# A change to a kernel

A Trainium2 kernel in raw Bass. Each change is traced through the code before it is run; then its result is given, and at the end why.

## The inputs

From the reference program:

~~~python
kernel_name = 'mk_adaln_ffn_d2_seqx_r8_d9a4bb'
~~~

The reference program's inputs, by name, type and shape:

~~~text
x: float32 [16, 128, 128]
itok_B_0_8: int32 [16]
itok_B_0_15: int32 [16]
L0_cond_W1: float32 [10, 128, 32]
L0_cond_b1: float32 [10, 32]
L0_cond_W2: float32 [10, 32, 128]
L0_cond_b2: float32 [10, 128]
L0_cond_gamma: float32 [10, 128]
L0_cond_beta: float32 [10, 128]
L0_ffn_wqkv: float32 [2, 128, 1536]
L0_ffn_q_scale: float32 [2, 64]
L0_ffn_k_scale: float32 [2, 64]
L0_ffn_wo: float32 [2, 512, 128]
L0_ffn_ln_g: float32 [2, 128]
L0_ffn_ln_b: float32 [2, 128]
L0_ffn_w1: float32 [2, 128, 682]
L0_ffn_b1: float32 [2, 682]
L0_ffn_w2: float32 [2, 341, 128]
L0_ffn_b2: float32 [2, 128]
L1_cond_weights: float32 [16, 128, 128]
L1_cond_b: float32 [16, 128]
L1_ffn_W_fc: float32 [512, 128]
L1_ffn_ln_w: float32 [512]
L1_ffn_ln_b: float32 [512]
L1_ffn_W_proj: float32 [128, 512]
~~~

## The kernel

This version passes the check below. Parts that the changes do not touch are left out, as marked.

~~~python
from contextlib import ExitStack
import numpy as np
import concourse.bass as bass
from concourse import mybir
F32 = mybir.dt.float32
BF16 = mybir.dt.bfloat16
I32 = mybir.dt.int32
F32R = mybir.dt.float32r
ACT = mybir.ActivationFunctionType
ALU = mybir.AluOpType
AX = mybir.AxisListType
P = 128
SEQS, TOK, DIM = 16, 128, 128
HALF = DIM // 2
HEADS, HD = 8, 64
INNER = HEADS * HD
DEPTH = 2
HID = int(DIM * 4 * 2 / 3)
NCH = 3
CH = -(-HID // NCH)
# ... lines 21 to 26 stand in the diff
SKEW = 130
WINDOW = 64
QK_SCALE = 8.0
LN_EPS = 1e-5
# ... lines 31 to 33 left out
class Chain:
    def __init__(self, eng, sem, base):
        self.eng, self.sem, self.base, self.n = eng, sem, base, 0
    def add(self, instruction):
        instruction.then_inc(self.sem, 1)
        self.n += 1
    def wait(self):
        self.eng.wait_ge(self.sem, self.base + self.n)
def rsqrt(vec, chain, x, y, t):
    chain.add(vec.tensor_scalar(y.bitcast(I32), x.bitcast(I32), -0.5, RSQRT_MAGIC, ALU.mult, ALU.add))
    for _ in range(NEWTON):
        chain.wait()
        chain.add(vec.tensor_tensor(t, y, y, ALU.mult))
        chain.wait()
        chain.add(vec.scalar_tensor_tensor(out=t, in0=t, scalar=-0.5, in1=x, op0=ALU.mult, op1=ALU.mult))
        chain.wait()
        chain.add(vec.scalar_tensor_tensor(out=y, in0=t, scalar=1.5, in1=y, op0=ALU.add, op1=ALU.mult))
    chain.wait()
# ... lines 52 to 56 left out
def at_least(eng, sem, value):
    if not isinstance(value, int) or value > 0:
        eng.wait_ge(sem, value)
class Memory:
    def __init__(self, nc, ctx):
        def sb(name, shape, dt=F32):
            return ctx.enter_context(nc.sbuf_tensor(name, shape, dt))
        self.bank = ctx.enter_context(nc.psum_tensor("bank", [P, 8, 512], F32))
        self.ident = sb("ident", [P, P])
        self.ident16 = sb("ident16", [P, P], BF16)
        self.mask16 = sb("mask16", [P, 4, TOK], BF16)
        self.mask = sb("mask", [P, TOK])
        self.rope = sb("rope", [P, 2, 2, HD])
        self.ones = sb("ones", [P, P])
        self.x_in = sb("x_in", [P, SEQS, DIM])
        self.xT = sb("xT", [P, SEQS, TOK])
# ... lines 73 to 92 stand in the diff
        self.w1 = sb("w1", [P, DEPTH, 2 * HID])
        self.w1s = [sb(f"w1_{k}", [P, DEPTH, 2 * HID], F32R) for k in ("hi", "lo")]
        self.w2 = sb("w2", [CH, DEPTH, NCH, DIM])
        self.b1 = sb("b1", [CH, DEPTH, 2 * NCH])
        self.b1eff = sb("b1eff", [CH, DEPTH, 2 * NCH])
        self.cols = sb("cols", [P, 3, DEPTH])
        self.qks = sb("qks", [P, DEPTH, 2, HD])
        self.tab = sb("tab", [P, DEPTH, 2, 2, HD])
        self.wf = sb("wf", [P, 2, FC])
        self.wneg = sb("wneg", [P, 2, FC])
        self.wfT = sb("wfT", [P, FC])
        self.wpT = sb("wpT", [P, FC // P, DIM])
# ... lines 105 to 220 stand in the diff
            for k in range(2):
                chain.add(vec.tensor_scalar(m.wneg[:, k, :], m.wf[:, k, :], -1.0, m.thr[:, k:k + 1],
                                            ALU.mult, ALU.is_gt))
            chain.wait()
            for k in range(2):
# ... lines 226 to 368 stand in the diff
        front_staged, value_staged, qk_mm, v_mm, v_sb = (
            sem(s) for s in ("front_staged", "value_staged", "qk_mm", "v_mm", "v_sb"))
        square_sb, rope_k, norm_ready, rotated, turn_mm, turned_sb = (
            sem(s) for s in ("square_sb", "rope_k", "norm_ready", "rotated", "turn_mm", "turned_sb"))
# ... lines 373 to 380 stand in the diff
        v = sb("v", [P, INNER])
        sq = sb("sq", [P, 2 * HEADS, HD])
        ta = sb("ta", [P, 2 * HEADS, HD])
# ... lines 384 to 391 left out
        scale = sb("scale", [P, 2, 4])
# ... lines 393 to 397 left out
        pT = sb("pT", [P, HEADS, TOK])
        oT = sb("oT", [P, 4, TOK])
        QK, PV, PS, PT, PO = 0, 2, 3, 5, 7
# ... lines 401 to 406 stand in the diff
            for i in range(-2, 2):
                step(i, True, i >= -1, i >= 0, i >= 1)
            with eng.Fori(2, SEQS - 3) as i:
# ... lines 410 to 413 left out
        def _(pe):
            def step(i, front, middle, current, back):
                if back:
                    at_least(pe, turned_sb, min(i + 1, SEQS) if isinstance(i, int) else i + 1)
                    for half in range(2):
                        pe.wait_ge(prob_ok, 2 * i - 1 + half)
# ... lines 420 to 519 left out
        def _(pool):
            def step(i, front, middle, current, back):
                if middle:
                    pool.wait_ge(norm_ready, i + 2)
                    pool.wait_ge(pool_steps, 2 * i + 4)
                    pool.tensor_tensor(rot[:, HEADS:, :], rot[:, HEADS:, :],
                                       inv[:, HEADS:].unsqueeze(2).broadcast_to([P, HEADS, HD]), ALU.mult).then_inc(rotated, 1)
                if current:
                    for half in range(2):
                        pool.wait_ge(inv_ready, 2 * i + 1 + half)
                        heads = slice(4 * half, 4 * half + 4)
                        pool.tensor_tensor(prob[:, heads, :], prob[:, heads, :],
                                           tinv[:, heads].unsqueeze(2).broadcast_to([P, 4, TOK]), ALU.mult)\
                            .then_inc(prob_ok, 1)
                if front:
                    pool.wait_ge(rope_k, i + 3)
                    at_least(pool, turn_mm, i + 2)
                    for k in range(2):
                        pool.tensor_tensor(rot[:, :, k * 32:k * 32 + 32], ta[:, :, k * 32:k * 32 + 32],
                                           tb[:, :, 32 - k * 32:64 - k * 32], ALU.add).then_inc(pool_steps, 1)
            steps(pool, step)
# ... lines 541 to 647 left out
def gated_ffn(nc, m, layer):
    with ExitStack() as ctx:
        sem = lambda name: ctx.enter_context(nc.semaphore(f"{name}{layer}"))
        sb = lambda name, shape: ctx.enter_context(nc.sbuf_tensor(f"{name}{layer}", shape, F32))
        staged, rows_mm, rows_sb, turn_mm, turn_sb, turn_lo, up_mm, gelu_sb, gate_sb, down_mm, res_ok, steps_sem = (
            sem(s) for s in ("f_staged", "f_rows_mm", "f_rows_sb", "f_turn_mm", "f_turn_sb", "f_turn_lo", "f_up_mm",
                             "f_gelu_sb", "f_gate_sb", "f_down_mm", "f_res_ok", "f_steps"))
# ... lines 655 to 659 left out
        stats = sb("f_stats", [P, GSEQ, 6])
        mv = sb("f_mv", [P, GSEQ, 2])
        ve = sb("f_ve", [P, GSEQ])
        rstd = sb("f_rstd", [P, GSEQ])
        tmp = sb("f_tmp", [P, GSEQ])
        PR, PT, PU, PD = 0, 1, 2, 6
        block = ctx.enter_context(nc.Block())
# ... lines 667 to 705 left out
        def _(act):
            def step(g, norm, products):
                if products:
                    for c, (_, n) in enumerate(CHUNKS):
                        act.wait_ge(up_mm, NCH * g + c + 1)
                        at_least(act, gate_sb, NCH * g + c - 1)
                        act.activation(gelu[0:n, c % 2, :], m.bank[0:n, PU + 2 * (c % 2) + 1, :], ACT.Gelu,
                                       bias=m.b1eff[0:n, layer, NCH + c:NCH + c + 1]).then_inc(gelu_sb, 1)
                if norm:
                    act.wait_ge(turn_mm, g + 2)
                    at_least(act, up_mm, NCH * (g + 1))
                    act.copy(hT[0][:, :], m.bank[:, PT, :]).then_inc(turn_sb, 1)
            steps(act, step)
        @block.vector
        def _(dve):
            vec = nc.vector
            def step(g, norm, products):
# ... lines 723 to 741 left out
                if norm:
                    dve.wait_ge(turn_sb, g + 2)
                    vec.tensor_tensor(hT[1][:, :], m.bank[:, PT, :], hT[0][:, :].bitcast(F32), ALU.subtract)\
                        .then_inc(turn_lo, 1)
                if products:
                    dve.wait_ge(down_mm, g + 1)
                    for k in range(2):
                        rows = slice(k * HALF, (k + 1) * HALF)
                        r = m.res[rows, bass.ds(g * GSEQ, GSEQ), k:k + TOK]
                        last = vec.scalar_tensor_tensor(
                            out=r, in0=m.bank[rows, PD, :].rearrange("p (s t) -> p s t", s=GSEQ),
                            scalar=m.cols[rows, 2, layer:layer + 1], in1=r, op0=ALU.add, op1=ALU.add)
                    last.then_inc(res_ok, 1)
            steps(dve, step)
def ternary_mlp(nc, m, a, out):
# ... lines 757 to 764 stand in the diff
        cT = sb("l_cT", [P, GSEQ, TOK])
        gl = sb("l_gl", [P, GSEQ, FC])
        gT = sb("l_gT", [P, FC // P, GTOK])
        oT = sb("l_oT", [P, GTOK])
        o = sb("l_o", [P, 2, GTOK])
        stats = sb("l_stats", [P, GSEQ, 6])
        mv = sb("l_mv", [P, GSEQ, 2])
        ve = sb("l_ve", [P, GSEQ])
        rstd = sb("l_rstd", [P, GSEQ])
        tmp = sb("l_tmp", [P, GSEQ])
        PC, PF, PT, PP, PB = 0, 1, 3, 5, 6
# ... lines 776 to 792 stand in the diff
            sp.wait_ge(stored, 16 * GROUPS)
        @block.tensor
# ... lines 795 to 804 stand in the diff
                pe.wait_ge(cond_sb, g + 1)
                for j in range(GSEQ):
                    at_least(pe, gelu_sb, GSEQ * g + j - 1)
                    pe.matmul(m.bank[:, PF + j % 2, :], cT[:, j, :], m.wfT[:, :], start=True, stop=True)\
                        .then_inc(fc_mm, 1)
            def turn(g):
                pe.wait_ge(norm_ok, g + 1)
                for c in range(FC // P):
                    at_least(pe, turn_sb, 4 * g + c - 1)
                    for j in range(GSEQ):
                        mm = pe.transpose(m.bank[:, PT + c % 2, j * P:(j + 1) * P], gl[:, j, c * P:(c + 1) * P],
                                          m.ident[:, :])
                    mm.then_inc(turn_mm, 1)
# ... lines 818 to 840 left out
        def _(act):
            def gelu(g):
                at_least(act, turn_mm, 4 * g)
                for j in range(GSEQ):
                    act.wait_ge(fc_mm, GSEQ * g + j + 1)
                    act.activation(gl[:, j, :], m.bank[:, PF + j % 2, :], ACT.Gelu).then_inc(gelu_sb, 1)
            def scaled(g):
                for c in range(FC // P):
                    act.wait_ge(turn_mm, 4 * g + c + 1)
                    if c == 0:
                        at_least(act, proj_mm, g)
                    act.activation(gT[:, c, :], m.bank[:, PT + c % 2, :], ACT.Identity,
                                   scale=m.ln1[:, 0, c:c + 1], bias=m.ln1[:, 1, c:c + 1]).then_inc(turn_sb, 1)
            gelu(0)
            for g in range(GROUPS):
                scaled(g)
                if g + 1 < GROUPS:
                    gelu(g + 1)
                act.wait_ge(back_mm, g + 1)
                at_least(act, stored, 16 * (g - 1))
                act.copy(o[:, g % 2, :], m.bank[:, PB, :]).then_inc(back_sb, 1)
        @block.vector
        def _(dve):
            vec = nc.vector
            def x1(g):
                for k in range(2):
                    rows = slice(k * HALF, (k + 1) * HALF)
                    s = slice(GSEQ * g, GSEQ * (g + 1))
                    last = vec.tensor_tensor(m.x1T[rows, s, :], m.res[rows, s, k:k + TOK], m.xT[rows, s, :], ALU.add)
                last.then_inc(x1_ok, 1)
            def bias(g):
# ... lines 872 to 878 stand in the diff
                chain = Chain(dve, steps_sem, g * LN_STEPS)
                layernorm_stats(vec, chain, gl, stats, mv, ve, rstd, tmp, FC)
                for j in range(GSEQ):
                    last = vec.tensor_scalar(gl[:, j, :], gl[:, j, :], mv[:, j, 0:1], rstd[:, j:j + 1],
                                             ALU.subtract, ALU.mult)
                last.then_inc(norm_ok, 1)
# ... lines 885 to 888 left out
            for g in range(GROUPS):
# ... lines 890 to 893 left out
                dve.wait_ge(proj_mm, g + 1)
                at_least(dve, back_mm, g)
                vec.tensor_tensor(oT[:, :], m.bank[:, PP, :],
                                  m.x1T[:, GSEQ * g:GSEQ * (g + 1), :].rearrange("p s t -> p (s t)"), ALU.add)\
                    .then_inc(sum_ok, 1)
                if g + 1 < GROUPS:
                    norm(g + 1)
# ... lines 901 to 910 stand in the diff
    i, j = np.arange(TOK)[:, None], np.arange(TOK)[None, :]
    masked = (i < j) | (i > j + WINDOW)
    mask = np.where(masked, -1e30, 0.0).astype(np.float32)
    half = np.arange(0, HD, 2, dtype=np.float32)
# ... lines 915 to 922 left out
    sin = sin * np.where(np.arange(HD) < HD // 2, 1.0, -1.0)
    rope = np.stack([np.stack([cos * xpos, cos / xpos], 1), np.stack([sin * xpos, sin / xpos], 1)], 1)
    return {
# ... lines 926 to 944 stand in the diff
        "W_fc": x["L1_ffn_W_fc"], "W_proj": x["L1_ffn_W_proj"], "ln_w": x["L1_ffn_ln_w"], "ln_b": x["L1_ffn_ln_b"],
    }
    arrays |= shape_constants()
# ... lines 948 to 957 left out
~~~

## The check

Each version is built for the chip and then run in the instruction-level simulator with its race detector on. The run must end, and the outputs must be finite and agree with the reference within bounds. A version can fail by a data race, a semaphore race, a deadlock, NaN or inf, wrong values, a read of memory that it has not written, or a refusal by the build. The simulator fills memory that was never written with NaN and refuses most reads of bytes that still belong to an earlier tile.

## Change 1, to the kernel above

~~~diff
--- before.py
+++ after.py
@@ -21,6 +21,7 @@
 CHUNKS = [(c * CH, min(CH, HID - c * CH)) for c in range(NCH)]
 ADIM = 32
 FC = 512
+W2_AT, GAMMA_AT, BETA_AT, B1_AT, COND = ADIM, ADIM + DIM, ADIM + DIM + 1, ADIM + DIM + 2, ADIM + DIM + 3
 GSEQ = 4
 GROUPS = SEQS // GSEQ
 GTOK = GSEQ * TOK
@@ -73,20 +74,8 @@
         self.res = sb("res", [P, SEQS, SKEW])
         self.x1T = sb("x1T", [P, SEQS, TOK])
         self.idx = sb("idx", [1, 2, SEQS], I32)
-        self.id8 = sb("id8", [10, SEQS], I32)
-        self.id15 = sb("id15", [16, SEQS], I32)
-        self.hot8 = sb("hot8", [10, SEQS])
-        self.hot15 = sb("hot15", [16, SEQS])
-        self.part = sb("part", [16, 1])
-        self.rows8 = sb("rows8", [10, ADIM + 2 * DIM])
-        self.rows15 = sb("rows15", [16, DIM])
-        self.b1T = sb("b1T", [ADIM, SEQS])
-        self.gammaT = sb("gammaT", [P, SEQS])
-        self.betaT = sb("betaT", [P, SEQS])
-        self.bcT = sb("bcT", [P, SEQS])
-        self.cw1 = sb("cw1", [P, GSEQ, ADIM])
-        self.cw2 = sb("cw2", [ADIM + 1, SEQS, DIM])
-        self.cwc = sb("cwc", [P, GSEQ, DIM])
+        self.cond = sb("cond", [P, SEQS, COND])
+        self.cwc = sb("cwc", [P, SEQS, DIM + 1])
         self.wqkv = sb("wqkv", [P, DEPTH, 3 * INNER])
         self.wqkv2 = [sb(f"wqkv_{k}", [P, DEPTH, 3 * INNER], F32R) for k in ("hi", "lo")]
         self.wo = sb("wo", [P, DEPTH, INNER // P, DIM])
@@ -105,116 +94,212 @@
         self.ln1 = sb("ln1", [P, 2, FC // P])
         self.absum = sb("absum", [P, 2])
         self.thr = sb("thr", [P, 2])
-def prepare(nc, m, a):
+def prepare_and_adapt(nc, m, a):
     with ExitStack() as ctx:
         sem = lambda name: ctx.enter_context(nc.semaphore(name))
-        x_loaded, const_loaded, cond_loaded, l1_loaded, l0_loaded = (
-            sem(s) for s in ("x_loaded", "const_loaded", "cond_loaded", "l1_loaded", "l0_loaded"))
-        filled, hot_ready, cond_mm, sums, sum_all = (
-            sem(s) for s in ("filled", "hot_ready", "cond_mm", "sums", "sum_all"))
-        steps, ternary, turned, b1_mm, split = (sem(s) for s in ("steps", "ternary", "turned", "b1_mm", "split"))
+        sb = lambda name, shape: ctx.enter_context(nc.sbuf_tensor(name, shape, F32))
+        idx_loaded, const_loaded, table_loaded, tern_loaded, qkv_loaded, w1_loaded, rest_loaded = (
+            sem(s) for s in ("idx_loaded", "const_loaded", "table_loaded", "tern_loaded", "qkv_loaded",
+                             "w1_loaded", "rest_loaded"))
+        x_loaded = [sem(f"x_loaded{g}") for g in range(GROUPS)]
+        cond_loaded = [[sem(f"cond_loaded{g}_{q}") for q in ("sp", "pool")] for g in range(GROUPS)]
+        filled, one_row, sums, sum_all, ternary, turned, b1_mm, split, scaled, w1_hi, prep_steps = (
+            sem(s) for s in ("filled", "one_row", "sums", "sum_all", "ternary", "turned", "b1_mm", "split", "scaled",
+                             "w1_hi", "prep_steps"))
+        xt_mm, xt_sb, h1_mm, h1_sb, ad_mm, sum_sb, xn_sb, xn_mm, res_sb, stat_steps = (
+            sem(s) for s in ("xt_mm", "xt_sb", "h1_mm", "h1_sb", "ad_mm", "sum_sb", "xn_sb", "xn_mm", "res_sb",
+                             "stat_steps"))
+        h1 = sb("h1", [ADIM + 1, 2, GSEQ, TOK])
+        xr = sb("xr", [P, SEQS, DIM])
+        stats = sb("c_stats", [P, SEQS, 6])
+        mv = sb("c_mv", [P, SEQS, 2])
+        ve = sb("c_ve", [P, SEQS])
+        rstd = sb("c_rstd", [P, SEQS])
+        tmp = sb("c_tmp", [P, SEQS])
+        PX, PH, PA, PN = 0, 2, 4, 6
         block = ctx.enter_context(nc.Block())
+        def load_cond(eng, g, j):
+            s = GSEQ * g + j
+            lang = eng.value_load(m.idx[0:1, 0, s:s + 1], min_val=0, max_val=9)
+            eng.dma_start(m.cond[:, s:s + 1, :], a["cond"][bass.ds(lang, 1), :, :].rearrange("o p n -> p o n"))\
+                .then_inc(cond_loaded[g][j // 2], 16)
+        def to_residual(scale_bias, g):
+            for j in range(GSEQ):
+                s = GSEQ * g + j
+                for k in range(2):
+                    rows = slice(k * HALF, (k + 1) * HALF)
+                    last = scale_bias(m.res[rows, s, k:k + TOK], m.bank[rows, PN + g % 2, j * P:(j + 1) * P],
+                                      m.cond[rows, s, GAMMA_AT:GAMMA_AT + 1], m.cond[rows, s, BETA_AT:BETA_AT + 1])
+            return last
         @block.sync
         def _(sp):
-            sp.dma_start(m.idx[:, 0, :], a["id8"].rearrange("(o s) -> o s", o=1)).then_inc(cond_loaded, 16)
-            sp.dma_start(m.idx[:, 1, :], a["id15"].rearrange("(o s) -> o s", o=1)).then_inc(cond_loaded, 16)
-            sp.dma_start(m.id8[:, :], a["id8"].partition_broadcast(10)).then_inc(cond_loaded, 16)
-            sp.dma_start(m.id15[:, :], a["id15"].partition_broadcast(16)).then_inc(cond_loaded, 16)
-            sp.dma_start(m.rows8[:, :], a["rows8"]).then_inc(cond_loaded, 16)
-            sp.dma_start(m.rows15[:, :], a["rows15"]).then_inc(cond_loaded, 16)
-            sp.dma_start(m.part[:, :], a["part"]).then_inc(cond_loaded, 16)
-            sp.dma_start(m.x_in[:, :, :], a["x"].rearrange("s t d -> t s d")).then_inc(x_loaded, 16)
-            sp.dma_start(m.wqkv[:, :, :], a["wqkv"].rearrange("l p n -> p l n")).then_inc(l0_loaded, 16)
-            sp.dma_start(m.w1[:, :, :], a["w1"].rearrange("l p n -> p l n")).then_inc(l0_loaded, 16)
-            sp.dma_start(m.wo[:, :, :, :], a["wo"].rearrange("l (c p) n -> p l c n", p=P)).then_inc(l0_loaded, 16)
+            sp.dma_start(m.idx[:, :, :], a["idx"].rearrange("k (o s) -> o k s", o=1)).then_inc(idx_loaded, 16)
+            sp.dma_start(m.ident[:, :], a["ident"]).then_inc(const_loaded, 16)
+            sp.wait_ge(idx_loaded, 16)
+            for g in range(GROUPS):
+                for j in range(2):
+                    load_cond(sp, g, j)
+            sp.dma_start(m.wqkv[:, :, :], a["wqkv"].rearrange("l p n -> p l n")).then_inc(qkv_loaded, 16)
+            for dst, name in ((m.mask[:, :], "mask"), (m.rope[:, :, :, :], "rope")):
+                sp.dma_start(dst, a[name]).then_inc(table_loaded, 16)
+            sp.dma_start(m.qks[:, :, :, :].rearrange("p l t d -> p (l t d)"),
+                         a["qks"].partition_broadcast(P)).then_inc(table_loaded, 16)
+            sp.dma_start(m.w1[:, :, :], a["w1"].rearrange("l p n -> p l n")).then_inc(w1_loaded, 16)
+            for k, name in enumerate(("ln_g0", "ln_b0", "b2")):
+                sp.dma_start(m.cols[:, k, :], a[name].rearrange("l p -> p l"),
+                             allow_slow_non_contiguous=True).then_inc(w1_loaded, 16)
             for c, (at, n) in enumerate(CHUNKS):
-                sp.dma_start(m.w2[0:n, :, c, :], a["w2"][:, at:at + n, :].rearrange("l p n -> p l n"))\
-                    .then_inc(l0_loaded, 16)
                 for half in range(2):
                     sp.dma_start(m.b1[0:n, :, half * NCH + c],
                                  a["b1"][:, half * HID + at:half * HID + at + n].rearrange("l p -> p l"),
-                                 allow_slow_non_contiguous=True).then_inc(l0_loaded, 16)
-            sp.wait_ge(x_loaded, 16)
-            sp.wait_ge(l0_loaded, 16 * (3 + 3 * NCH))
-        @block.scalar
-        def _(act):
-            for dst, name in ((m.ident[:, :], "ident"), (m.mask[:, :], "mask"),
-                              (m.rope[:, :, :, :], "rope")):
-                act.dma_start(dst, a[name]).then_inc(const_loaded, 16)
-            act.dma_start(m.wf[:, 0, :].rearrange("p (c n) -> p c n", c=4),
-                          a["W_fc"].rearrange("(c p) n -> p c n", p=P)).then_inc(l1_loaded, 16)
-            act.dma_start(m.wf[:, 1, :], a["W_proj"]).then_inc(l1_loaded, 16)
+                                 allow_slow_non_contiguous=True).then_inc(w1_loaded, 16)
+            sp.dma_start(m.wo[:, :, :, :], a["wo"].rearrange("l (c p) n -> p l c n", p=P)).then_inc(rest_loaded, 16)
+            for c, (at, n) in enumerate(CHUNKS):
+                sp.dma_start(m.w2[0:n, :, c, :], a["w2"][:, at:at + n, :].rearrange("l p n -> p l n"))\
+                    .then_inc(rest_loaded, 16)
             for k, name in enumerate(("ln_w", "ln_b")):
-                act.dma_start(m.ln1[:, k, :], a[name].rearrange("(c p) -> p c", p=P),
-                              allow_slow_non_contiguous=True).then_inc(l1_loaded, 16)
-            for k, name in enumerate(("ln_g0", "ln_b0", "b2")):
-                act.dma_start(m.cols[:, k, :], a[name].rearrange("l p -> p l"),
-                              allow_slow_non_contiguous=True).then_inc(const_loaded, 16)
-            act.dma_start(m.qks[:, :, :, :].rearrange("p l t d -> p (l t d)"),
-                          a["qks"].partition_broadcast(P)).then_inc(const_loaded, 16)
-            act.wait_ge(const_loaded, 16 * 7)
-            act.wait_ge(l1_loaded, 16 * 4)
+                sp.dma_start(m.ln1[:, k, :], a[name].rearrange("(c p) -> p c", p=P),
+                             allow_slow_non_contiguous=True).then_inc(rest_loaded, 16)
+            sp.wait_ge(rest_loaded, 16 * (3 + NCH))
         @block.gpsimd
         def _(pool):
             pool.memset(m.ones[:, :], 1.0).then_inc(filled, 1)
-            pool.memset(m.res[:, :, :], 0.0).then_inc(filled, 1)
-            pool.wait_ge(l0_loaded, 16 * (3 + 3 * NCH))
+            pool.wait_ge(idx_loaded, 16)
+            for g in range(GROUPS):
+                for j in range(2, GSEQ):
+                    load_cond(pool, g, j)
+                if g == 0:
+                    pool.wait_ge(filled, 1)
+                    pool.memset(m.res[:, :, :], 0.0).then_inc(filled, 1)
             for layer in range(DEPTH):
-                pool.tensor_copy(m.wqkv2[0][:, layer, :], m.wqkv[:, layer, :]).then_inc(split, 1)
                 pool.wait_ge(split, layer + 1)
                 pool.tensor_tensor(m.wqkv2[1][:, layer, :], m.wqkv[:, layer, :],
                                    m.wqkv2[0][:, layer, :].bitcast(F32), ALU.subtract)
         @block.tensor
         def _(pe):
-            pe.wait_ge(hot_ready, 2)
-            pe.matmul(m.bank[0:ADIM, 0, 0:SEQS], m.rows8[:, 0:ADIM], m.hot8[:, :], start=True, stop=True)
-            pe.matmul(m.bank[:, 1, 0:SEQS], m.rows8[:, ADIM:ADIM + DIM], m.hot8[:, :], start=True, stop=True)
-            pe.matmul(m.bank[:, 2, 0:SEQS], m.rows8[:, ADIM + DIM:], m.hot8[:, :], start=True, stop=True)
-            pe.matmul(m.bank[:, 3, 0:SEQS], m.rows15[:, :], m.hot15[:, :], start=True, stop=True)\
-                .then_inc(cond_mm, 1)
+            def turn_x(g):
+                pe.wait_ge(x_loaded[g], 16)
+                at_least(pe, xt_sb, g - 1)
+                for j in range(GSEQ):
+                    mm = pe.transpose(m.bank[:, PX + g % 2, j * P:(j + 1) * P], m.x_in[:, GSEQ * g + j, :],
+                                      m.ident[:, :])
+                mm.then_inc(xt_mm, 1)
+            def down_project(g):
+                pe.wait_ge(xt_sb, g + 1)
+                for loaded in cond_loaded[g]:
+                    pe.wait_ge(loaded, 16 * GSEQ // 2)
+                at_least(pe, h1_sb, g - 1)
+                for j in range(GSEQ):
+                    mm = pe.matmul(m.bank[0:ADIM, PH + g % 2, j * P:(j + 1) * P], m.cond[:, GSEQ * g + j, 0:ADIM],
+                                   m.xT[:, GSEQ * g + j, :], start=True, stop=True)
+                mm.then_inc(h1_mm, 1)
+            def up_project(g):
+                pe.wait_ge(h1_sb, g + 1)
+                at_least(pe, sum_sb, g - 1)
+                for j in range(GSEQ):
+                    mm = pe.matmul(m.bank[:, PA + g % 2, j * P:(j + 1) * P], h1[:, g % 2, j, :],
+                                   m.cond[0:ADIM + 1, GSEQ * g + j, W2_AT:W2_AT + DIM], start=True, stop=True)
+                mm.then_inc(ad_mm, 1)
+            def turn_back(g):
+                pe.wait_ge(xn_sb, g + 1)
+                at_least(pe, res_sb, g - 1)
+                for j in range(GSEQ):
+                    mm = pe.transpose(m.bank[:, PN + g % 2, j * P:(j + 1) * P], xr[:, GSEQ * g + j, :],
+                                      m.ident[:, :])
+                mm.then_inc(xn_mm, 1)
+            pe.wait_ge(const_loaded, 16)
+            turn_x(0)
+            turn_x(1)
             pe.wait_ge(filled, 1)
             pe.wait_ge(sums, 2)
-            pe.matmul(m.bank[:, 4, 0:2], m.ones[:, :], m.absum[:, :], start=True, stop=True).then_inc(sum_all, 1)
-            pe.wait_ge(l0_loaded, 16 * (3 + 3 * NCH))
-            pe.wait_ge(const_loaded, 16 * 7)
+            pe.matmul(m.bank[:, PN, 0:2], m.ones[:, :], m.absum[:, :], start=True, stop=True).then_inc(sum_all, 1)
+            down_project(0)
+            turn_x(2)
+            down_project(1)
+            pe.wait_ge(one_row, 1)
+            up_project(0)
+            turn_x(3)
+            down_project(2)
+            up_project(1)
+            down_project(3)
+            up_project(2)
+            up_project(3)
+            pe.wait_ge(ternary, 1)
+            for k in range(2):
+                for c in range(4):
+                    mm = pe.transpose(m.bank[:, PX + k, c * P:(c + 1) * P], m.wf[:, k, c * P:(c + 1) * P],
+                                      m.ident[:, :])
+            mm.then_inc(turned, 1)
+            turn_back(0)
+            turn_back(1)
+            pe.wait_ge(w1_loaded, 16 * (4 + 2 * NCH))
             for layer in range(DEPTH):
                 for k in range(2 * NCH):
                     at, n = CHUNKS[k % NCH]
                     at += (k // NCH) * HID
-                    mm = pe.matmul(m.bank[0:n, 5, layer * 2 * NCH + k:layer * 2 * NCH + k + 1],
+                    mm = pe.matmul(m.bank[0:n, PH, layer * 2 * NCH + k:layer * 2 * NCH + k + 1],
                                    m.w1[:, layer, at:at + n], m.cols[:, 1, layer:layer + 1],
                                    start=True, stop=True)
             mm.then_inc(b1_mm, 1)
-            pe.wait_ge(ternary, 1)
-            for c in range(4):
-                pe.transpose(m.bank[:, 6, c * P:(c + 1) * P], m.wf[:, 0, c * P:(c + 1) * P], m.ident[:, :])
-            for c in range(4):
-                mm = pe.transpose(m.bank[:, 7, c * P:(c + 1) * P], m.wf[:, 1, c * P:(c + 1) * P], m.ident[:, :])
-            mm.then_inc(turned, 1)
+            turn_back(2)
+            turn_back(3)
+        @block.scalar
+        def _(act):
+            for g in range(GROUPS):
+                act.dma_start(m.x_in[:, GSEQ * g:GSEQ * (g + 1), :],
+                              a["x"][GSEQ * g:GSEQ * (g + 1), :, :].rearrange("s t d -> t s d"))\
+                    .then_inc(x_loaded[g], 16)
+            act.dma_start(m.wf[:, 0, :].rearrange("p (c n) -> p c n", c=4),
+                          a["W_fc"].rearrange("(c p) n -> p c n", p=P)).then_inc(tern_loaded, 16)
+            act.dma_start(m.wf[:, 1, :], a["W_proj"]).then_inc(tern_loaded, 16)
+            def copy_x(g):
+                act.wait_ge(xt_mm, g + 1)
+                act.copy(m.xT[:, GSEQ * g:GSEQ * (g + 1), :].rearrange("p s t -> p (s t)"),
+                         m.bank[:, PX + g % 2, :]).then_inc(xt_sb, 1)
+            def relu(g):
+                act.wait_ge(h1_mm, g + 1)
+                at_least(act, ad_mm, g - 1)
+                for j in range(GSEQ):
+                    last = act.activation(h1[0:ADIM, g % 2, j, :], m.bank[0:ADIM, PH + g % 2, j * P:(j + 1) * P],
+                                          ACT.Relu, bias=m.cond[0:ADIM, GSEQ * g + j, B1_AT:B1_AT + 1])
+                last.then_inc(h1_sb, 1)
+            def residual_of(g):
+                act.wait_ge(xn_mm, g + 1)
+                to_residual(lambda dst, src, gamma, beta: act.activation(dst, src, ACT.Identity, scale=gamma,
+                                                                         bias=beta), g).then_inc(res_sb, 1)
+            copy_x(0)
+            copy_x(1)
+            relu(0)
+            copy_x(2)
+            relu(1)
+            copy_x(3)
+            relu(2)
+            relu(3)
+            act.wait_ge(qkv_loaded, 16)
+            for layer in range(DEPTH):
+                act.copy(m.wqkv2[0][:, layer, :], m.wqkv[:, layer, :]).then_inc(split, 1)
+            act.wait_ge(turned, 1)
+            act.copy(m.wfT[:, :], m.bank[:, PX, :])
+            act.copy(m.wpT[:, :, :].rearrange("p c n -> p (c n)"), m.bank[:, PX + 1, :])
+            act.wait_ge(filled, 2)
+            residual_of(0)
+            act.wait_ge(res_sb, 2)
+            residual_of(2)
+            for layer in range(DEPTH):
+                act.wait_ge(scaled, layer + 1)
+                act.copy(m.w1s[0][:, layer, :], m.w1[:, layer, :]).then_inc(w1_hi, 1)
         @block.vector
         def _(dve):
             vec = nc.vector
-            chain = Chain(dve, steps, 0)
-            dve.wait_ge(cond_loaded, 16 * 7)
-            vec.tensor_scalar(m.hot8[:, :], m.id8[:, :], m.part[0:10, :], None, ALU.is_equal).then_inc(hot_ready, 1)
-            vec.tensor_scalar(m.hot15[:, :], m.id15[:, :], m.part[:, :], None, ALU.is_equal).then_inc(hot_ready, 1)
-            dve.wait_ge(cond_mm, 1)
-            vec.tensor_copy(m.b1T[:, :], m.bank[0:ADIM, 0, 0:SEQS])
-            vec.tensor_copy(m.gammaT[:, :], m.bank[:, 1, 0:SEQS])
-            vec.tensor_copy(m.betaT[:, :], m.bank[:, 2, 0:SEQS])
-            vec.tensor_copy(m.bcT[:, :], m.bank[:, 3, 0:SEQS])
-            dve.wait_ge(const_loaded, 16 * 7)
-            vec.tensor_copy(m.ident16[:, :], m.ident[:, :])
-            vec.tensor_copy(m.mask16[:, :, :], m.mask[:, :].unsqueeze(1).broadcast_to([P, 4, TOK]))
-            for layer in range(DEPTH):
-                for k in range(2):
-                    vec.tensor_tensor(m.tab[:, layer, k, :, :], m.rope[:, k, :, :], m.qks[:, layer, :, :], ALU.mult)
-            dve.wait_ge(l1_loaded, 16 * 4)
+            chain = Chain(dve, prep_steps, 0)
+            vec.memset(h1[ADIM:ADIM + 1, :, :, :], 1.0).then_inc(one_row, 1)
+            dve.wait_ge(tern_loaded, 16 * 2)
             for k in range(2):
                 vec.tensor_reduce(m.absum[:, k:k + 1], m.wf[:, k, :], AX.X, ALU.add, apply_absolute_value=True)\
                     .then_inc(sums, 1)
             dve.wait_ge(sum_all, 1)
-            chain.add(vec.tensor_scalar(m.thr[:, :], m.bank[:, 4, 0:2], 1.0 / (FC * DIM), 1e-6, ALU.mult, ALU.add))
+            chain.add(vec.tensor_scalar(m.thr[:, :], m.bank[:, PN, 0:2], 1.0 / (FC * DIM), 1e-6,
+                                        ALU.mult, ALU.add))
             chain.wait()
             chain.add(vec.tensor_scalar(m.thr[:, :], m.thr[:, :], 0.5, None, ALU.mult))
             chain.wait()
@@ -226,143 +311,80 @@
                 last = vec.scalar_tensor_tensor(out=m.wf[:, k, :], in0=m.wf[:, k, :], scalar=m.thr[:, k:k + 1],
                                                 in1=m.wneg[:, k, :], op0=ALU.is_gt, op1=ALU.subtract)
             last.then_inc(ternary, 1)
+            norm_chain = Chain(dve, stat_steps, 0)
+            def add_adapter(g):
+                dve.wait_ge(ad_mm, g + 1)
+                s = slice(GSEQ * g, GSEQ * (g + 1))
+                vec.tensor_tensor(xr[:, s, :].rearrange("p s t -> p (s t)"), m.bank[:, PA + g % 2, :],
+                                  m.x_in[:, s, :].rearrange("p s t -> p (s t)"), ALU.add).then_inc(sum_sb, 1)
+                dve.wait_ge(sum_sb, g + 1)
+                row_stats(vec, norm_chain, xr[:, s, :], stats[:, s, :])
+            def normalise(g):
+                s = slice(GSEQ * g, GSEQ * (g + 2))
+                inverse_deviation(vec, norm_chain, stats[:, s, :], mv[:, s, :], ve[:, s], rstd[:, s], tmp[:, s],
+                                  DIM)
+                for h in (g, g + 1):
+                    for t in range(GSEQ * h, GSEQ * (h + 1)):
+                        last = vec.tensor_scalar(xr[:, t, :], xr[:, t, :], mv[:, t, 0:1], rstd[:, t:t + 1],
+                                                 ALU.subtract, ALU.mult)
+                    last.then_inc(xn_sb, 1)
+            def residual_of(g):
+                dve.wait_ge(xn_mm, g + 1)
+                dve.wait_ge(res_sb, g)
+                to_residual(lambda dst, src, gamma, beta: vec.tensor_scalar(dst, src, gamma, beta,
+                                                                            ALU.mult, ALU.add), g)\
+                    .then_inc(res_sb, 1)
+            add_adapter(0)
+            add_adapter(1)
+            normalise(0)
+            add_adapter(2)
+            add_adapter(3)
+            normalise(2)
+            dve.wait_ge(const_loaded, 16)
+            dve.wait_ge(table_loaded, 16 * 3)
+            vec.tensor_copy(m.ident16[:, :], m.ident[:, :])
+            vec.tensor_copy(m.mask16[:, :, :], m.mask[:, :].unsqueeze(1).broadcast_to([P, 4, TOK]))
+            for layer in range(DEPTH):
+                for k in range(2):
+                    vec.tensor_tensor(m.tab[:, layer, k, :, :], m.rope[:, k, :, :], m.qks[:, layer, :, :], ALU.mult)
+            residual_of(1)
             dve.wait_ge(b1_mm, 1)
             for layer in range(DEPTH):
+                vec.tensor_scalar(m.w1[:, layer, :], m.w1[:, layer, :], m.cols[:, 0, layer:layer + 1],
+                                  None, ALU.mult).then_inc(scaled, 1)
                 for k in range(2 * NCH):
                     n = CHUNKS[k % NCH][1]
                     vec.tensor_tensor(m.b1eff[0:n, layer, k:k + 1],
-                                      m.bank[0:n, 5, layer * 2 * NCH + k:layer * 2 * NCH + k + 1],
+                                      m.bank[0:n, PH, layer * 2 * NCH + k:layer * 2 * NCH + k + 1],
                                       m.b1[0:n, layer, k:k + 1], ALU.add)
-                chain.add(vec.tensor_scalar(m.w1[:, layer, :], m.w1[:, layer, :], m.cols[:, 0, layer:layer + 1],
-                                            None, ALU.mult))
-                chain.wait()
-                chain.add(vec.tensor_copy(m.w1s[0][:, layer, :], m.w1[:, layer, :]))
-                chain.wait()
+            residual_of(3)
+            for layer in range(DEPTH):
+                dve.wait_ge(w1_hi, layer + 1)
                 vec.tensor_tensor(m.w1s[1][:, layer, :], m.w1[:, layer, :], m.w1s[0][:, layer, :].bitcast(F32),
                                   ALU.subtract)
-            dve.wait_ge(turned, 1)
-            vec.tensor_copy(m.wfT[:, :], m.bank[:, 6, :])
-            vec.tensor_copy(m.wpT[:, :, :].rearrange("p c n -> p (c n)"), m.bank[:, 7, :])
-def conditioned_adapter(nc, m, a):
-    with ExitStack() as ctx:
-        sem = lambda name: ctx.enter_context(nc.semaphore(name))
-        sb = lambda name, shape: ctx.enter_context(nc.sbuf_tensor(name, shape, F32))
-        w_loaded, w2_loaded, xt_mm, xt_sb, h1_mm, h1_sb = (
-            sem(s) for s in ("w_loaded", "w2_loaded", "xt_mm", "xt_sb", "h1_mm", "h1_sb"))
-        ad_mm, xn_sb, xn_mm, res_sb, steps, one_row, sum_sb = (
-            sem(s) for s in ("ad_mm", "xn_sb", "xn_mm", "res_sb", "cond_steps", "one_row", "sum_sb"))
-        h1 = sb("h1", [ADIM + 1, GSEQ, TOK])
-        xr = sb("xr", [P, GSEQ, DIM])
-        xn = sb("xn", [P, GSEQ, DIM])
-        stats = sb("c_stats", [P, GSEQ, 6])
-        mv = sb("c_mv", [P, GSEQ, 2])
-        ve = sb("c_ve", [P, GSEQ])
-        rstd = sb("c_rstd", [P, GSEQ])
-        tmp = sb("c_tmp", [P, GSEQ])
-        PX, PH, PA, PN = 0, 1, 2, 3
-        block = ctx.enter_context(nc.Block())
-        @block.sync
-        def _(sp):
-            with sp.Fori(0, SEQS) as s:
-                lang = sp.value_load(m.idx[0:1, 0, bass.ds(s, 1)], min_val=0, max_val=9)
-                sp.dma_start(m.cw2[:, bass.ds(s, 1), :],
-                             a["cw2"][bass.ds(lang, 1), :, :].rearrange("o p n -> p o n")).then_inc(w2_loaded, 16)
-            sp.wait_ge(w2_loaded, 16 * SEQS)
-        @block.gpsimd
-        def _(pool):
-            pool.memset(h1[ADIM:ADIM + 1, :, :], 1.0).then_inc(one_row, 1)
-        @block.tensor
-        def _(pe):
-            pe.wait_ge(one_row, 1)
-            for g in range(GROUPS):
-                at_least(pe, xt_sb, g)
-                for j in range(GSEQ):
-                    mm = pe.transpose(m.bank[:, PX, j * P:(j + 1) * P], m.x_in[:, GSEQ * g + j, :], m.ident[:, :])
-                mm.then_inc(xt_mm, 1)
-                pe.wait_ge(xt_sb, g + 1)
-                pe.wait_ge(w_loaded, 16 * GSEQ * (g + 1))
-                at_least(pe, h1_sb, g)
-                for j in range(GSEQ):
-                    mm = pe.matmul(m.bank[0:ADIM, PH, j * P:(j + 1) * P], m.cw1[:, j, :],
-                                   m.xT[:, GSEQ * g + j, :], start=True, stop=True)
-                mm.then_inc(h1_mm, 1)
-                pe.wait_ge(h1_sb, g + 1)
-                if g == 0:
-                    pe.wait_ge(w2_loaded, 16 * SEQS)
-                at_least(pe, sum_sb, g)
-                for j in range(GSEQ):
-                    mm = pe.matmul(m.bank[:, PA, j * P:(j + 1) * P], h1[:, j, :],
-                                   m.cw2[:, GSEQ * g + j, :], start=True, stop=True)
-                mm.then_inc(ad_mm, 1)
-                pe.wait_ge(xn_sb, g + 1)
-                at_least(pe, res_sb, g)
-                for j in range(GSEQ):
-                    mm = pe.transpose(m.bank[:, PN, j * P:(j + 1) * P], xn[:, j, :], m.ident[:, :])
-                mm.then_inc(xn_mm, 1)
-        @block.scalar
-        def _(act):
-            for g in range(GROUPS):
-                at_least(act, h1_mm, g)
-                for j in range(GSEQ):
-                    lang = act.value_load(m.idx[0:1, 0, GSEQ * g + j:GSEQ * g + j + 1], min_val=0, max_val=9)
-                    act.dma_start(m.cw1[:, j:j + 1, :],
-                                  a["cw1"][bass.ds(lang, 1), :, :].rearrange("o p n -> p o n"))\
-                        .then_inc(w_loaded, 16)
-                act.wait_ge(xt_mm, g + 1)
-                act.copy(m.xT[:, GSEQ * g:GSEQ * (g + 1), :].rearrange("p s t -> p (s t)"), m.bank[:, PX, :])\
-                    .then_inc(xt_sb, 1)
-                act.wait_ge(h1_mm, g + 1)
-                at_least(act, ad_mm, g)
-                for j in range(GSEQ):
-                    s = GSEQ * g + j
-                    last = act.activation(h1[0:ADIM, j, :], m.bank[0:ADIM, PH, j * P:(j + 1) * P], ACT.Relu,
-                                          bias=m.b1T[:, s:s + 1])
-                last.then_inc(h1_sb, 1)
-            act.wait_ge(w_loaded, 16 * SEQS)
-        @block.vector
-        def _(dve):
-            vec = nc.vector
-            chain = Chain(dve, steps, 0)
-            for g in range(GROUPS):
-                dve.wait_ge(ad_mm, g + 1)
-                vec.tensor_tensor(xr[:, :, :].rearrange("p s t -> p (s t)"), m.bank[:, PA, :],
-                                  m.x_in[:, GSEQ * g:GSEQ * (g + 1), :].rearrange("p s t -> p (s t)"), ALU.add)\
-                    .then_inc(sum_sb, 1)
-                dve.wait_ge(sum_sb, g + 1)
-                layernorm_stats(vec, chain, xr, stats, mv, ve, rstd, tmp, DIM)
-                at_least(dve, xn_mm, g)
-                for j in range(GSEQ):
-                    last = vec.tensor_scalar(xn[:, j, :], xr[:, j, :], mv[:, j, 0:1], rstd[:, j:j + 1],
-                                             ALU.subtract, ALU.mult)
-                last.then_inc(xn_sb, 1)
-                dve.wait_ge(xn_mm, g + 1)
-                for j in range(GSEQ):
-                    s = GSEQ * g + j
-                    for k in range(2):
-                        rows = slice(k * HALF, (k + 1) * HALF)
-                        last = vec.tensor_scalar(m.res[rows, s, k:k + TOK], m.bank[rows, PN, j * P:(j + 1) * P],
-                                                 m.gammaT[rows, s:s + 1], m.betaT[rows, s:s + 1],
-                                                 ALU.mult, ALU.add)
-                last.then_inc(res_sb, 1)
-def layernorm_stats(vec, chain, rows, stats, mv, ve, rstd, tmp, width):
-    for j in range(GSEQ):
+def row_stats(vec, chain, rows, stats):
+    for j in range(rows.shape[1]):
         chain.add(vec.bn_stats(stats[:, j, :], rows[:, j, :]))
+def inverse_deviation(vec, chain, stats, mv, ve, rstd, tmp, width):
     chain.wait()
     (me, qe), (mo, qo) = ((stats[:, :, 3 * k + 1], stats[:, :, 3 * k + 2]) for k in range(2))
-    chain.add(vec.tensor_tensor(mv[:, :, 0], me, mo, ALU.add))
-    chain.add(vec.tensor_tensor(tmp[:, :], me, mo, ALU.subtract))
-    chain.add(vec.tensor_tensor(ve[:, :], qe, qo, ALU.add))
+    mean = mv[:, :, 0]
+    chain.add(vec.tensor_tensor(mean, me, mo, ALU.add))
+    chain.add(vec.tensor_tensor(tmp, me, mo, ALU.subtract))
+    chain.add(vec.tensor_tensor(ve, qe, qo, ALU.add))
     chain.wait()
-    chain.add(vec.tensor_scalar(mv[:, :, 0], mv[:, :, 0], 0.5, None, ALU.mult))
-    chain.add(vec.scalar_tensor_tensor(out=tmp[:, :], in0=tmp[:, :], scalar=0.25, in1=tmp[:, :],
-                                       op0=ALU.mult, op1=ALU.mult))
-    chain.add(vec.tensor_scalar(ve[:, :], ve[:, :], 1.0 / width, LN_EPS, ALU.mult, ALU.add))
+    chain.add(vec.tensor_scalar(mean, mean, 0.5, None, ALU.mult))
+    chain.add(vec.scalar_tensor_tensor(out=tmp, in0=tmp, scalar=0.25, in1=tmp, op0=ALU.mult, op1=ALU.mult))
+    chain.add(vec.tensor_scalar(ve, ve, 1.0 / width, LN_EPS, ALU.mult, ALU.add))
     chain.wait()
-    chain.add(vec.tensor_tensor(ve[:, :], ve[:, :], tmp[:, :], ALU.add))
+    chain.add(vec.tensor_tensor(ve, ve, tmp, ALU.add))
     chain.wait()
-    rsqrt(vec, chain, ve[:, :], rstd[:, :], tmp[:, :])
+    rsqrt(vec, chain, ve, rstd, tmp)
+def layernorm_stats(vec, chain, rows, stats, mv, ve, rstd, tmp, width):
+    row_stats(vec, chain, rows, stats)
+    inverse_deviation(vec, chain, stats, mv, ve[:, :], rstd[:, :], tmp[:, :], width)
 LN_STEPS = GSEQ + 7 + RSQRT_OPS
-def attention(nc, m, layer):
+def attention(nc, m, a, layer):
     with ExitStack() as ctx:
         sem = lambda name: ctx.enter_context(nc.semaphore(f"{name}{layer}"))
         sb = lambda name, shape: ctx.enter_context(nc.sbuf_tensor(f"{name}{layer}", shape, F32))
@@ -373,8 +395,8 @@
         score_mm, shift_ready, prob_sb, inv_ready, prob_ok, probT_mm, probT_sb = (
             sem(s) for s in ("score_mm", "shift_ready", "prob_sb", "inv_ready", "prob_ok", "probT_mm",
                              "probT_sb"))
-        out_mm, out_sb, y_mm, res_ok, max_steps, pool_steps, value_hi, front_hi = (
-            sem(s) for s in ("out_mm", "out_sb", "y_mm", "res_ok", "max_steps", "pool_steps",
+        map_loaded, out_mm, out_sb, y_mm, res_ok, max_steps, pool_steps, value_hi, front_hi = (
+            sem(s) for s in ("map_loaded", "out_mm", "out_sb", "y_mm", "res_ok", "max_steps", "pool_steps",
                              "value_hi", "front_hi"))
         hf, hv = ([ctx.enter_context(nc.sbuf_tensor(f"{name}_{k}{layer}", [P, TOK], F32R)) for k in ("hi", "lo")]
                   for name in ("hf", "hv"))
@@ -401,6 +423,15 @@
         norm_n = 2 + 3 * NEWTON
         norm_step = [sem(f"norm_step{k}_") for k in range(norm_n)]
         block = ctx.enter_context(nc.Block())
+        @block.sync
+        def _(sp):
+            if layer == 0:
+                with sp.Fori(0, SEQS) as s:
+                    subject = sp.value_load(m.idx[0:1, 1, bass.ds(s, 1)], min_val=0, max_val=15)
+                    sp.dma_start(m.cwc[:, bass.ds(s, 1), :],
+                                 a["cwc"][bass.ds(subject, 1), :, :].rearrange("o p n -> p o n"))\
+                        .then_inc(map_loaded, 16)
+                sp.wait_ge(map_loaded, 16 * SEQS)
         def residual(s):
             return m.res[:, bass.ds(s, 1), 0:TOK].rearrange("p o t -> p (o t)")
         def steps(eng, step):
@@ -757,8 +788,8 @@
     with ExitStack() as ctx:
         sem = lambda name: ctx.enter_context(nc.semaphore(name))
         sb = lambda name, shape: ctx.enter_context(nc.sbuf_tensor(name, shape, F32))
-        w_loaded, x1_ok, cond_mm, cond_sb, fc_mm, gelu_sb, norm_ok, turn_mm, turn_sb = (
-            sem(s) for s in ("l_w_loaded", "l_x1_ok", "l_cond_mm", "l_cond_sb", "l_fc_mm", "l_gelu_sb",
+        x1_ok, cond_mm, cond_sb, fc_mm, gelu_sb, norm_ok, turn_mm, turn_sb = (
+            sem(s) for s in ("l_x1_ok", "l_cond_mm", "l_cond_sb", "l_fc_mm", "l_gelu_sb",
                              "l_norm_ok", "l_turn_mm", "l_turn_sb"))
         proj_mm, sum_ok, back_mm, back_sb, stored, steps_sem = (
             sem(s) for s in ("l_proj_mm", "l_sum_ok", "l_back_mm", "l_back_sb", "l_stored", "l_steps"))
@@ -776,17 +807,7 @@
         block = ctx.enter_context(nc.Block())
         @block.sync
         def _(sp):
-            def load(g):
-                for j in range(GSEQ):
-                    subject = sp.value_load(m.idx[0:1, 1, GSEQ * g + j:GSEQ * g + j + 1], min_val=0, max_val=15)
-                    sp.dma_start(m.cwc[:, j:j + 1, :],
-                                 a["cwc"][bass.ds(subject, 1), :, :].rearrange("o p n -> p o n"))\
-                        .then_inc(w_loaded, 16)
-            load(0)
             for g in range(GROUPS):
-                if g + 1 < GROUPS:
-                    sp.wait_ge(cond_mm, g + 1)
-                    load(g + 1)
                 sp.wait_ge(back_sb, g + 1)
                 sp.dma_start(out[GSEQ * g:GSEQ * (g + 1), :, :].rearrange("s t d -> t s d"),
                              o[:, g % 2, :].rearrange("p (s d) -> p s d", s=GSEQ)).then_inc(stored, 16)
@@ -795,10 +816,9 @@
         def _(pe):
             def up(g):
                 pe.wait_ge(x1_ok, g + 1)
-                pe.wait_ge(w_loaded, 16 * GSEQ * (g + 1))
                 at_least(pe, cond_sb, g)
                 for j in range(GSEQ):
-                    mm = pe.matmul(m.bank[:, PC, j * P:(j + 1) * P], m.cwc[:, j, :], m.x1T[:, GSEQ * g + j, :],
+                    mm = pe.matmul(m.bank[:, PC, j * P:(j + 1) * P], m.cwc[:, GSEQ * g + j, 0:DIM], m.x1T[:, GSEQ * g + j, :],
                                    start=True, stop=True)
                 mm.then_inc(cond_mm, 1)
             def fc(g):
@@ -872,7 +892,7 @@
                 dve.wait_ge(cond_mm, g + 1)
                 at_least(dve, fc_mm, GSEQ * g)
                 vec.tensor_tensor(cT[:, :, :], m.bank[:, PC, :].rearrange("p (s t) -> p s t", s=GSEQ),
-                                  m.bcT[:, GSEQ * g:GSEQ * (g + 1)].unsqueeze(2).broadcast_to([P, GSEQ, TOK]),
+                                  m.cwc[:, GSEQ * g:GSEQ * (g + 1), DIM:DIM + 1].broadcast_to([P, GSEQ, TOK]),
                                   ALU.add).then_inc(cond_sb, 1)
             def norm(g):
                 dve.wait_ge(gelu_sb, GSEQ * (g + 1))
@@ -901,10 +921,9 @@
 def program(nc, a, out):
     with ExitStack() as ctx:
         m = Memory(nc, ctx)
-        prepare(nc, m, a)
-        conditioned_adapter(nc, m, a)
+        prepare_and_adapt(nc, m, a)
         for layer in range(DEPTH):
-            attention(nc, m, layer)
+            attention(nc, m, a, layer)
             gated_ffn(nc, m, layer)
         ternary_mlp(nc, m, a, out)
 def shape_constants():
@@ -926,19 +945,21 @@
         "ident": np.eye(P, dtype=np.float32),
         "mask": mask,
         "rope": rope.astype(np.float32),
-        "part": np.arange(16, dtype=np.float32)[:, None],
     }
 def kernel(**inputs):
     import concourse.bacc as bacc
     from concourse.bass_utils import run_bass_kernel_spmd
     x = {k: np.asarray(v) for k, v in inputs.items()}
+    cond = np.zeros((x["L0_cond_W1"].shape[0], P, COND), np.float32)
+    cond[:, :, 0:ADIM] = x["L0_cond_W1"]
+    cond[:, 0:ADIM, W2_AT:W2_AT + DIM] = x["L0_cond_W2"]
+    cond[:, ADIM, W2_AT:W2_AT + DIM] = x["L0_cond_b2"]
+    cond[:, :, GAMMA_AT] = x["L0_cond_gamma"]
+    cond[:, :, BETA_AT] = x["L0_cond_beta"]
+    cond[:, 0:ADIM, B1_AT] = x["L0_cond_b1"]
     arrays = {
-        "x": x["x"], "id8": x["itok_B_0_8"], "id15": x["itok_B_0_15"],
-        "rows8": np.concatenate([x["L0_cond_b1"], x["L0_cond_gamma"], x["L0_cond_beta"]], axis=1),
-        "rows15": x["L1_cond_b"],
-        "cw1": x["L0_cond_W1"],
-        "cw2": np.concatenate([x["L0_cond_W2"], x["L0_cond_b2"][:, None, :]], axis=1),
-        "cwc": x["L1_cond_weights"],
+        "x": x["x"], "idx": np.stack([x["itok_B_0_8"], x["itok_B_0_15"]]), "cond": cond,
+        "cwc": np.concatenate([x["L1_cond_weights"], x["L1_cond_b"][:, :, None]], axis=2),
         "wqkv": x["L0_ffn_wqkv"], "wo": x["L0_ffn_wo"], "w1": x["L0_ffn_w1"], "w2": x["L0_ffn_w2"],
         "b1": x["L0_ffn_b1"], "b2": x["L0_ffn_b2"], "ln_g0": x["L0_ffn_ln_g"], "ln_b0": x["L0_ffn_ln_b"],
         "qks": np.stack([x["L0_ffn_q_scale"], x["L0_ffn_k_scale"]], axis=1).reshape(-1),
~~~

### Trace

1. Hunks in order.
- Constants: `W2_AT`=32, `GAMMA_AT`=160, `BETA_AT`=161, `B1_AT`=162, `COND`=163.
- `Memory`: the id, hot, rows, `b1T`, `gammaT`, `betaT`, `bcT`, `cw1` and `cw2` buffers go. `cond` [P,16,163] arrives and `cwc` becomes [P,16,129].
- `prepare` and `conditioned_adapter` fuse into one block with banks PX 0/1, PH 2/3, PA 4/5, PN 6/7, new semaphores, `h1` doubled, and `xr` for 16 sequences.
- `layernorm_stats` is split into `row_stats` and `inverse_deviation`.
- `attention` takes `a`, and at layer 0 SP loads `cwc` on `map_loaded`.
- `ternary_mlp` loses `w_loaded` and its loads, and indexes `cwc` by sequence.
- `program` and the host arrays change: `cond`, `idx` and an extended `cwc`.

2. Host layout. W1 goes to columns 0:32, W2 to rows 0:32 of 32:160, b2 to row 32 of the same columns, gamma and beta to 160 and 161, and b1 to rows 0:32 of 162. The readers are `m.cond[:, s, 0:ADIM]`, `m.cond[0:ADIM + 1, s, W2_AT:W2_AT + DIM]` (33 rows against 33 rows of `h1`), and the three single columns. They agree. For `cwc`, column 128 holds b with the output feature on the partition, as `bcT` did. `[P,4,1].broadcast_to([P,4,128])` is consistent. `idx` [2,16] becomes [1,2,16], with row 0 for language and row 1 for subject, as before.

3. DMA counts.
- `cond_loaded[g][q]` gets two DMAs, 32; the wait is `16 * GSEQ // 2` = 32.
- `table_loaded`: mask, rope, qks = 48; the wait is 16*3.
- `w1_loaded`: w1, 3 cols, 6 b1 = 10; the wait is 16*(4+6).
- `rest_loaded`: wo, 3 w2, 2 ln = 6; the wait is 16*(3+3).
- `tern_loaded`: 2, and 2 are waited for. `x_loaded[g]`, `const_loaded`, `qkv_loaded` and `idx_loaded` get one each and wait for 16.
Every wait is for the full sum. The Trainium skill's DMA page warns that partial counts do not show which DMA landed, and no wait here is partial. Each semaphore also has a waiter before the block ends.

4. Could PE, ACT and DVE lock each other?
- PE does turn_x 0 and 1, then waits for `filled` 1 (Pool's first instruction) and `sums` 2 (DVE after `tern_loaded`), and issues the sum.
- down(0) needs `xt_sb` 1. turn_x(2) needs 1. down(1) needs `xt_sb` 2. up(0) needs `h1_sb` 1, from ACT relu(0) after copy_x(1).
- turn_x(3) needs `xt_sb` 2. down(2) needs `xt_sb` 3 and `h1_sb` 1; ACT's copy_x(2) comes after relu(0) and needs only `xt_mm` 3.
- up(1) needs `h1_sb` 2; relu(1) needs `h1_mm` 2. down(3) needs `xt_sb` 4; copy_x(3) needs `xt_mm` 4, already issued.
- up(2) needs `h1_sb` 3 (relu(2) needs `h1_mm` 3 and `ad_mm` 1) and `sum_sb` 1. up(3) needs `h1_sb` 4 and `sum_sb` 2. DVE reaches add_adapter after the ternary work, which needs only `sum_all`.
All of these advance.

5. Second half of the order. PE waits for `ternary`, transposes and increments `turned`. turn_back(0) and (1) need `xn_sb` 1 and 2 from normalise(0), which needs `ad_mm` 2. ACT residual(0) needs `xn_mm` 1 and gives `res_sb` 1. DVE residual(1) waits for `xn_mm` 2 and `res_sb` 1, giving 2. ACT waits for 2, then `xn_mm` 3. PE turn_back(2) needs `xn_sb` 3 (normalise(2), before residual(1)) and `res_sb` 1. turn_back(3) needs 2. DVE scales w1 after `b1_mm`, which PE increments before turn_back(2), then residual(3) needs `res_sb` 3 from ACT. ACT then waits for `scaled`, already issued. The last wait, `w1_hi`, follows from ACT. No cycle.

6. Is `res_sb`, incremented by two engines, a semaphore race? Each increment is behind a wait for the previous value: 1 from ACT, 2 from DVE after `wait_ge(res_sb, 1)`, 3 from ACT after 2, 4 from DVE after 3. Only one increment can meet each wait. `filled` is ordered too: Pool waits for 1 before the second memset. The other counters each have one engine incrementing in FIFO order.

7. PSUM banks.
- turn_x(2) rewrites bank 0 after `xt_sb` 1, and turn_x(3) rewrites bank 1 after 2.
- The ternary transposes reuse banks 0/1; `xt_sb` 4 was waited for in down(3).
- The b1 columns use bank 2; relu(2)'s read is closed by `h1_sb` 3 in up(2).
- Banks 4/5 are reused under `sum_sb` 1 and 2.
- The threshold sum uses bank 6, which DVE reads before `ternary`; turn_back(0) comes after that wait.
- turn_back(2) rewrites bank 6 after `res_sb` 1, turn_back(3) rewrites 7 after 2.
- ACT and DVE evacuate 6 and 7, different banks. DVE reads bank 2 for b1eff while PE writes 6/7.
No two engines meet in one bank.

8. SBUF hazards. relu(2) rewrites `h1[:,0]` after `ad_mm` 1 and relu(3) rewrites half 1 after 2. The ones row sits at partition 32, written by DVE; `pe.wait_ge(one_row, 1)` precedes up(0). relu's bias column comes through `h1_mm`, behind PE's wait on both `cond_loaded` semaphores. `res` is zeroed by Pool; ACT waits for `filled` 2, and DVE inherits that from `res_sb` 1. `w1` is read by PE before `b1_mm`, scaled afterwards, read by ACT behind `scaled`, and subtracted behind `w1_hi`. Pool's low half of wqkv waits for `split`, which ACT raises after `qkv_loaded`.

9. Same-engine reads on DVE: the skill's Vector page says DRAIN does not make read-after-write safe. add_adapter waits for `sum_sb` g+1 before `bn_stats`; `inverse_deviation` opens with `chain.wait()`, covering all 8 stats of both groups; `rsqrt` ends in a wait before `mv` and `rstd` serve as scalars. normalise(0) takes sequences 0:8 and normalise(2) takes 8:16. Two chains use two semaphores, `prep_steps` and `stat_steps`, so their bases of 0 do not mix. The per-group count stays 4+7+RSQRT_OPS, matching `LN_STEPS`. Calls with whole tensors use `rows.shape[1]` = `GSEQ` for `gl`.

10. Operand legality. ACT writes F32R copies, a form `act.copy(hT[0]...)` also takes. Activation with [64,1] scale and bias from SBUF and a PSUM input is legal. Pool touches no PSUM. Pool's DMAs are plain float32 copies; the skill ties only transposes to the hardware queues.

11. `cwc` at layer 0: 16 trips of 16, waited for as 256 inside the attention block; the first reader is `up(0)` in `ternary_mlp`, several blocks later. SP value-loads `idx`, unmodified since its load. The removed `w_loaded` wait in the MLP and the `cond_mm` wait guarding overwrite are both unneeded since every sequence has its own slot. Whether an elided attention line clashes with the name `a` cannot be seen.

12. Space: `cond` 10432 plus `cwc` 8256 replaces about 13 KiB, so growth is under 6 KiB. Persistent buffers come to near 131 KB per partition, and the new block adds `h1` 4096, `xr` 8192 and under 1 KiB of statistics. That is far from the limit of about 208 KiB.

13. Nothing found leads to a failure. The riskiest new access is the shared evacuation of banks 6/7 into `res` by two engines; `dve.wait_ge(res_sb, g)` together with `act.wait_ge(res_sb, 2)` closes it. The forecast is a pass, with residual doubt over unseen lines.

Verdict before the run: it passes the check (chance of passing: 87 in 100).

### Result

The version failed with a semaphore race.

~~~text
SemaphoreRace: Activation (I-4038) waits for semaphore $252 l_stored >= 16, which can be met by SP (I-3762) (incremented it to 16) and also by SP (I-3764) (incremented it to 32): on hardware the wait may pass after either.
~~~

## Trying a fix

Activation's wait for `l_stored` >= 16 is `at_least(act, stored, 16 * (g - 1))` at g = 2. It means SP's store 0 (I-3762, to 16). SP issues store 1 (I-3764, to 32) after `back_sb` 2, which ACT raises before that wait, so store 1 follows neither the wait nor store 0's completion. Step 11 called the removed waits unneeded. Removing `load(g + 1)` and its PE wait on `w_loaded` set this off; their completions, queued between stores, likely carried the order. A repair must put each store's increment behind the previous one. An SP wait for 16 * g does so in one line; a semaphore per half of `o` would need more edits. The printed load semaphores are awaited at full totals and need no mend.

~~~diff
--- before.py
+++ after.py
@@ -810,4 +810,5 @@
             for g in range(GROUPS):
                 sp.wait_ge(back_sb, g + 1)
+                at_least(sp, stored, 16 * g)
                 sp.dma_start(out[GSEQ * g:GSEQ * (g + 1), :, :].rearrange("s t d -> t s d"),
                              o[:, g % 2, :].rearrange("p (s d) -> p s d", s=GSEQ)).then_inc(stored, 16)
~~~

Store g now starts only after all g earlier stores have completed, so ACT's thresholds 16 and 32 are reached before any uncounted increment can begin. SP's new waits count only stores it has already issued, so no cycle arises, and the last wait stays at 64. No memory or semaphore is added. The remaining risk is another fault hidden behind this message, though the message concerns the last stage. Chance of passing: 90 in 100.

The patched version passed the check.

The run confirms that an SP wait between stores ends the semaphore race; the version was not run on a chip. The patch cures the fault but orders more than is needed: stores 0 and 1 read different halves of `o` and can no longer overlap, and the wait for 48 before store 3 protects no later ACT wait. So the try's "must put each store's increment behind the previous one" is too strong: store 3 already follows ACT's wait for 32 through `back_sb` 4, and with a counter per half, store 1 would need no order after store 0. What ordered the stores earlier remains a guess at left-out lines.

## Why change 1 failed

The deciding rule is that an increment which a wait does not count must be ordered after the wait or after the increments it counts. The Trainium skill's DMA page adds that the increments of two DMAs sharing a semaphore can mix to reach 16. The wait guards `act.copy(o[:, g % 2, :], ...)`, so a chip could store wrong rows from `o[:, 0, :]`. Before the change, no printed wait on `stored` separated stores 0 and 1 either.

The trace in hindsight. Step 11 went wrong. It judged the removed `w_loaded` and `cond_mm` waits by the `cwc` hazard alone and never asked what else those waits and loads ordered on SP.

Step 3 counted the semaphores of the fused block and passed over `stored`, for which ACT's waits for 16 and 32 are partial. Step 13 then named the evacuation into `res` as the riskiest access, and its forecast of a pass was wrong. Step 6 closed the other counters as having "one engine incrementing in FIFO order"; that reason fails for DMA increments, where one issuing queue gives no completion order. Putting g = 2 into `at_least(act, stored, 16 * (g - 1))` and comparing the result with the stores that SP may have issued by then showed the hazard before the run. The patched version adds an explicit order, although the reason why the earlier kernel escaped the report is not settled by the printed code.

To carry over. When a change removes DMA loads and their waits from a queue, recheck every remaining DMA counter on that queue: a wait below the total that may have been issued by then does not identify which transfer finished, unless each increment that it does not count is ordered after the wait or after the increments that it counts. For a double-buffered store, a semaphore per buffer half can give that order, and so can a wait for the counted stores before the next store is issued.
